# A change to a kernel

A Trainium2 kernel in raw Bass. Each change is traced through the code before it is run; then its result is given, and at the end why.

## The inputs

From the reference program:

~~~python
kernel_name = 'mk_decoder_preln_d4_seqx_r8_9e10e4'
~~~

The reference program's inputs, by name, type and shape:

~~~text
x: float32 [4, 256, 128]
ctx_768: float32 [4, 512, 96]
mask_BxS2_bk0: bool [4, 512]
L0_attn_W: float32 [128, 384]
L0_attn_b: float32 [384]
L0_xattn_Wq: float32 [128, 1024]
L0_xattn_Wk: float32 [96, 1024]
L0_xattn_Wv: float32 [96, 1024]
L0_xattn_Wo: float32 [1024, 128]
L0_xattn_bo: float32 [128]
L0_xattn_q_down: float32 [128, 32]
L0_xattn_q_up: float32 [32, 1024]
L0_xattn_q_alpha: float32 [1]
L0_xattn_k_down: float32 [96, 32]
L0_xattn_k_up: float32 [32, 1024]
L0_xattn_k_alpha: float32 [1]
L0_xattn_v_down: float32 [96, 32]
L0_xattn_v_up: float32 [32, 1024]
L0_xattn_v_alpha: float32 [1]
L0_xattn_o_down: float32 [1024, 32]
L0_xattn_o_up: float32 [32, 128]
L0_xattn_o_alpha: float32 [1]
L0_xattn_Wk_ipa: float32 [96, 1024]
L0_xattn_Wv_ipa: float32 [96, 1024]
L0_ffn_ln1_w: float32 [128]
L0_ffn_ln2_w: float32 [128]
L0_ffn_wqkv: float32 [192, 128]
L0_ffn_wo: float32 [128, 128]
L0_ffn_gate_w: float32 [8, 128]
L0_ffn_w13: float32 [8, 512, 128]
L0_ffn_w2: float32 [8, 128, 256]
L1_attn_Wqkv: float32 [128, 384]
L1_attn_bqkv: float32 [384]
L1_attn_Wout: float32 [128, 128]
L1_attn_bout: float32 [128]
L1_xattn_wq: float32 [128, 128]
L1_xattn_bq: float32 [128]
L1_xattn_wk: float32 [96, 128]
L1_xattn_bk: float32 [128]
L1_xattn_wv: float32 [96, 128]
L1_xattn_bv: float32 [128]
L1_xattn_wo: float32 [128, 128]
L1_xattn_bo: float32 [128]
L1_ffn_W_r: float32 [128, 128]
L1_ffn_W_k: float32 [128, 128]
L1_ffn_W_v: float32 [128, 128]
L1_ffn_mu_r: float32 [128]
L1_ffn_mu_k: float32 [128]
L2_attn_Q: float32 [16, 64, 128]
L2_attn_K: float32 [16, 64, 128]
L2_attn_V: float32 [16, 64, 128]
L2_attn_O: float32 [128, 1024]
L2_xattn_ln_x_g: float32 [96]
L2_xattn_ln_x_b: float32 [96]
L2_xattn_ln_l_g: float32 [128]
L2_xattn_ln_l_b: float32 [128]
L2_xattn_qn_g: float32 [64]
L2_xattn_kn_g: float32 [64]
L2_xattn_Wq: float32 [128, 128]
L2_xattn_Wkv: float32 [256, 96]
L2_xattn_Wlkv: float32 [256, 128]
L2_xattn_Wo: float32 [128, 128]
L2_xattn_bo: float32 [128]
L2_ffn_w_gate: float32 [352, 128]
L2_ffn_w_up: float32 [352, 128]
L2_ffn_w_down: float32 [128, 352]
L3_attn_Wq: float32 [128, 64]
L3_attn_Wk: float32 [128, 64]
L3_attn_Wv: float32 [128, 128]
L3_xattn_w_q: float32 [128, 1024]
L3_xattn_w_kv: float32 [96, 2048]
L3_xattn_w_out: float32 [1024, 128]
L3_xattn_b_out: float32 [128]
L3_ffn_Wqkv: float32 [6, 128, 3072]
L3_ffn_q_scale: float32 [6, 64]
L3_ffn_k_scale: float32 [6, 64]
L3_ffn_Wo: float32 [6, 1024, 128]
L3_ffn_ln_g: float32 [6, 128]
L3_ffn_ln_b: float32 [6, 128]
L3_ffn_W1: float32 [6, 128, 682]
L3_ffn_b1: float32 [6, 682]
L3_ffn_W2: float32 [6, 341, 128]
L3_ffn_b2: float32 [6, 128]
~~~

## The kernel

This version passes the check below. Parts that the changes do not touch are left out, as marked.

~~~python
from contextlib import ExitStack
import numpy as np
import concourse.bass as bass
from concourse import mybir
F32 = mybir.dt.float32
BF16 = mybir.dt.bfloat16
U8 = mybir.dt.uint8
I32 = mybir.dt.int32
ALU = mybir.AluOpType
ACT = mybir.ActivationFunctionType
AX = mybir.AxisListType
P = 128
B, N, D = 4, 256, 128
T = B * N
NT = T // P
QT = N // P
M, C = 512, 96
MT = B * M // P
KT = M // P
BANK = 512
H, DH = 16, 64
HS = D // H
PAIRS = H // 2
# ... lines 24 to 31 left out
DEPTH, GLU, WINDOW, QK_SCALE = 6, int(D * 4 * 2 / 3), 32, 8.0
KEYS = DH + WINDOW
# ... lines 34 to 37 left out
        self.sem, self.base, self.per, self.step = sem, base, per, step
# ... lines 39 to 56 left out
    def __init__(self, engine, mm, out, after=(), stored=0):
        self.engine, self.mm, self.out, self.after, self.stored = engine, mm, out, after, stored
# ... lines 59 to 67 left out
def decoder(nc, a, out):
    ctx = ExitStack()
    with ctx:
# ... lines 71 to 77 left out
        def copy(engine, dst, src, scale=1.0):
# ... lines 79 to 96 left out
        ident16 = sb("ident16", [P, P], BF16)
# ... lines 98 to 126 left out
        def columns(c0, c1=None):
# ... lines 128 to 140 left out
        def chunk_block(chunks, n=0, iters=1, tag=""):
# ... lines 142 to 145 left out
            with ps("bank", [P, slots, BANK]) as bank, nc.Block() as block:
                @block.tensor
                def _(pe):
                    for j, c in enumerate(chunks):
                        for e, k in emptied_before(chunks, j, slots):
                            pe.wait_ge(emptied[e].sem, emptied[e].at(n, k))
                        c.mm(bank[:, j % slots, :]).then_inc(filled.sem, 1)
                def empty(eng, e):
                    for j, c in enumerate(chunks):
                        if c.engine == e:
                            eng.wait_ge(filled.sem, filled.at(n, j + 1))
                            c.out(bank[:, j % slots, :]).then_inc(emptied[e].sem, 1)
# ... lines 158 to 163 left out
        def keep_warm(bank, times=WARM):
# ... lines 165 to 181 left out
            with ps("bank", [P, 4, BANK]) as bank, nc.Block() as block:
# ... lines 183 to 255 left out
        def attention(units, head=(), wide=1):
# ... lines 257 to 259 left out
            G = len(turns[0])
# ... lines 261 to 266 left out
            maxed = signal("max_ready", U)
            exped = signal("probs_ready", U)
# ... lines 269 to 273 left out
            with ExitStack() as inner:
# ... lines 275 to 281 left out
                def _(pe):
# ... lines 283 to 288 left out
                    for s in range(U + lag_v):
                        if s < U:
                            pe.wait_ge(exped.sem, exped.at(0, max(0, s - slots + 1)))
                            units[s].scores(scores[:, s % slots, :]).then_inc(scored.sem, 1)
                        t = s - 2
                        if 0 <= t < U:
                            pe.wait_ge(exped.sem, exped.at(0, t + 1))
# ... lines 296 to 327 left out
                def _(act):
                    empty(act, "act")
                    for s in range(U + 2):
                        if s < U:
                            nk = units[s].nk
                            act.wait_ge(maxed.sem, maxed.at(0, s + 1))
                            act.wait_ge(flipped.sem, flipped.at(0, max(0, s - 2) * G))
                            nc.scalar.activation(probs[:, s % 3, 0:nk], scores[:, s % slots, 0:nk], ACT.Exp,
                                                 bias=negmax[:, s:s + 1], accum_out=rowsum[:, s:s + 1]).then_inc(exped.sem, 1)
# ... lines 337 to 339 left out
                def _(dve):
                    empty(dve, "dve")
                    for s in range(U + lag_v):
                        if s < U:
                            nk = units[s].nk
                            dve.wait_ge(scored.sem, scored.at(0, s + 1))
                            nc.vector.tensor_reduce(negmax[:, s:s + 1], scores[:, s % slots, 0:nk], AX.X, ALU.max,
                                                    negate=True).then_inc(maxed.sem, 1)
                        t = s - 2
                        if 0 <= t < U:
                            dve.wait_ge(exped.sem, exped.at(0, t + 1))
# ... lines 351 to 358 left out
        def mm_T(w, srcT, c0, k=P, m=P, cols_n=HALF):
            return lambda o: nc.tensor.matmul(o[0:m, 0:cols_n], w, srcT[0:k, c0:c0 + cols_n], start=True, stop=True)
        def mm_tok(srcT, w, t0, k=P, m=D, bias=None, tiles=4):
            def f(o):
                if bias is not None:
                    row = bias.rearrange("p (o m) -> p o m", o=1).to_broadcast([1, tiles, m])
# ... lines 365 to 389 left out
        def out_chunks(first, acc, w, bias=None):
# ... lines 391 to 443 left out
        def quads(kind, v_quads, vbias=None):
# ... lines 445 to 449 left out
            S = len(steps)
            scored, maxed = signal("unit_scored", 2 * S), signal("unit_maxed", 2 * S)
            exped = signal("unit_exped", 4 * S)
# ... lines 453 to 460 left out
            with ExitStack() as inner:
                q_more = inner.enter_context(nc.sbuf_tensor(kind + "_q_more", [P, 2, T], F32))
                turned_more = inner.enter_context(nc.sbuf_tensor(kind + "_turned_more", [P, 4, BANK], F32))
                pr = inner.enter_context(nc.sbuf_tensor(kind + "_probs", [P, 3 * GROUP, BANK], F32))
# ... lines 465 to 470 left out
                def rows_of(i):
                    return slice(i * RANK, (i + 1) * RANK)
# ... lines 473 to 485 left out
                def _(pe):
                    for s in range(S + VALUES):
                        for half in range(2):
                            pair = (2 * half, 2 * half + 1)
                            if s < S:
# ... lines 491 to 493 left out
                                if s:
                                    pe.wait_ge(exped.sem, exped.at(0, 4 * (s - 1) + 2 * half + 2))
# ... lines 496 to 499 left out
                                if not cross:
                                    m, c0 = mask_of(qt)
# ... lines 502 to 539 left out
                def _(act):
                    nc.scalar.activation(q_of(1), qT[:, 0, :], ACT.Copy, scale=quad_mask[:, 1:2]).then_inc(cut["act"].sem, 1)
                    for s in range(S + VALUES):
                        for half in range(2):
                            if 0 <= s - TURN < S:
                                move_turned(act, 0, s - TURN, half)
                            if s < S:
                                nk = nk_of(steps[s][2])
                                act.wait_ge(maxed.sem, maxed.at(0, 2 * s + half + 1))
                                if s >= 3:
                                    act.wait_ge(flipped.sem, flipped.at(0, 4 * (s - 3) + 2 * half + 2))
                                for i in (2 * half, 2 * half + 1):
                                    c = s % 3 * GROUP + i
                                    nc.scalar.activation(probs_of(s, i)[:, 0:nk], scores[:, i, 0:nk], ACT.Exp, bias=negmax[:, c:c + 1],
                                                         accum_out=rowsum[:, c:c + 1]).then_inc(exped.sem, 1)
                        v = s - VALUES
                        if 0 <= v < S and steps[v][1] == QUADS - 1:
# ... lines 557 to 559 left out
                            own, done = outT[:, t * P:(t + 1) * P], heads[:, qt, 0:P]
# ... lines 561 to 563 left out
                def _(pool):
                    nc.gpsimd.tensor_tensor(q_of(2), qT[:, 0, :], quad_mask[:, 2:3].to_broadcast([P, T]), ALU.mult).then_inc(cut["pool"].sem, 1)
                    for s in range(S):
                        nk = nk_of(steps[s][2])
                        pool.wait_ge(inverted.sem, inverted.at(0, s + 1))
                        for half in range(2):
                            c = s % 3 * GROUP + 2 * half
                            own = pr[:, c:c + 2, 0:nk]
# ... lines 572 to 574 left out
                def _(dve):
                    for j in (0, 3):
                        nc.vector.tensor_scalar(q_of(j), qT[:, 0, :], quad_mask[:, j:j + 1], None, ALU.mult).then_inc(cut["dve"].sem, 1)
                    for s in range(S + TURN):
                        if 1 <= s <= S:
                            dve.wait_ge(exped.sem, exped.at(0, 4 * s))
                            nc.vector.reciprocal(columns_of(rowinv, s - 1), columns_of(rowsum, s - 1)).then_inc(inverted.sem, 1)
                        for half in range(2):
                            if s < S:
                                nk, c = nk_of(steps[s][2]), s % 3 * GROUP + 2 * half
                                dve.wait_ge(scored.sem, scored.at(0, 2 * s + half + 1))
                                nc.vector.tensor_reduce(negmax[:, c:c + 2], scores[:, 2 * half:2 * half + 2, 0:nk], AX.X, ALU.max,
                                                        negate=True).then_inc(maxed.sem, 1)
                            if 0 <= s - TURN < S:
                                move_turned(dve, 1, s - TURN, half)
        def quad_values(v_quads, engine, o, t0, n=4):
            dealt = o[:, 0:n * D].rearrange("p (t i j d) -> p t i j d", t=n, i=4, j=4)
            for j in range(4):
                own = v_quads[:, j, t0:t0 + n, :].rearrange("p t (i j d) -> p t i j d", i=4, j=4)
# ... lines 594 to 620 left out
        def paired(kind, ins, w_o, pr, ipa=False):
# ... lines 622 to 627 left out
            U = 4 * GROUPS
# ... lines 629 to 631 left out
            where = {v.name: j for j, v in enumerate(ins)}
# ... lines 633 to 635 left out
            maxed = signal("unit_maxed", U, PAIRS)
            exped = signal("unit_exped", U, PAIRS)
# ... lines 638 to 672 left out
            with ExitStack() as inner:
# ... lines 674 to 693 left out
                def _(pe):
                    def wait_in(n, name):
                        e = chunks[where[name]].engine
                        pe.wait_ge(in_emptied[e].sem, in_emptied[e].at(n, emptied_to(where[name], e)))
# ... lines 698 to 705 left out
                    def step(s, i, live):
                        pair, g, qt = half_at(s, 0, live)
                        if pair is not None:
# ... lines 709 to 713 left out
                            pe.wait_ge(exped.sem, exped.at(n, 4 * (g - 1) + 2 * qt + 2))
                            nk, t = nk_of(qt), QT * g + qt
                            k0 = g * (M if cross else N)
                            for h in range(2):
                                rows = pair_rows(h)
                                last = nc.tensor.matmul(scores[:, 2 * qt + h, 0:nk], qM[rows, 0, t * P:(t + 1) * P], kT[rows, k0:k0 + nk],
# ... lines 720 to 722 left out
                            if not cross:
                                for h in range(2):
                                    nc.tensor.matmul(scores[:, 2 * qt + h, nk - P:nk], ident16[:, :], masks16[:, CAUSAL, :],
# ... lines 726 to 733 left out
                        for p, part in enumerate(parts):
                            pair, g = part_at(s, TURN, p, live)
                            if pair is not None:
                                n = i + pair
                                pe.wait_ge(shared.sem, shared.at(n, 4 * g + 4))
                                for h in range(2):
                                    pe.wait_ge(moved[h].sem, moved[h].at(n, NP_ * g + p))
                                    c0 = 0
                                    for j, q0 in part:
                                        for qt in range(q0, QT):
                                            last = nc.tensor.transpose(flip[:, h, c0:c0 + P], pr[:, slot(g, qt, h), j * P:(j + 1) * P],
                                                                       ident[:, :])
                                            c0 += P
                                    last.then_inc(flipped.sem, 1)
                        fill(s, i, live, True)
                        for p, part in enumerate(parts):
                            pair, g = part_at(s, VALUES, p, live)
                            if pair is not None:
# ... lines 752 to 759 left out
                                c0, v0 = 0, g * (KT if cross else QT)
                                for j, q0 in part:
                                    w = (QT - q0) * P
                                    for h in range(2):
                                        rows = pair_rows(h)
                                        last = nc.tensor.matmul(heads[rows, q0 * P:QT * P], V[:, v0 + j, rows], turned[:, 2 * p + h, c0:c0 + w],
                                                                start=(j == 0), stop=(j == parts[-1][-1][0]))
                                    c0 += w
# ... lines 768 to 770 left out
                def _(act):
                    def step(s, i, live):
                        pair, g, qt = half_at(s, 0, live)
                        if pair is not None:
                            n, nk = i + pair, nk_of(qt)
                            act.wait_ge(flipped.sem, flipped.at(n, FLIPS * (g - GROUPS + 1)))
                            for h in range(2):
                                u = 4 * g + 2 * qt + h
                                act.wait_ge(maxed.sem, maxed.at(n, u + 1))
                                for w, (k0, k1) in enumerate(((0, nk - IPA), (nk - IPA, nk)) if ipa else ((0, nk),)):
                                    last = nc.scalar.activation(pr[:, slot(g, qt, h), k0:k1], scores[:, 2 * qt + h, k0:k1], ACT.Exp,
                                                                bias=negmax[:, u * tail + w:u * tail + w + 1],
                                                                accum_out=rowsum[:, u * tail + w:u * tail + w + 1])
                                last.then_inc(exped.sem, 1)
# ... lines 785 to 795 left out
                def _(pool):
                    def step(s, i, live):
                        pair, g, qt = half_at(s, 1, live)
                        if pair is not None:
                            n, nk = i + pair, nk_of(qt)
                            pool.wait_ge(inverted.sem, inverted.at(n, 2 * g + qt + 1))
                            for h in range(2):
                                u = 4 * g + 2 * qt + h
                                for w, (k0, k1) in enumerate(((0, nk - IPA), (nk - IPA, nk)) if ipa else ((0, nk),)):
                                    own = pr[:, slot(g, qt, h), k0:k1]
                                    last = nc.gpsimd.tensor_tensor(own, own, rowinv[:, u * tail + w:u * tail + w + 1].to_broadcast([P, k1 - k0]), ALU.mult)
# ... lines 807 to 809 left out
                def _(dve):
                    def step(s, i, live):
                        pair, g, qt = half_at(s, 1, live)
                        if pair is not None:
                            n, u = i + pair, 4 * g + 2 * qt
                            dve.wait_ge(exped.sem, exped.at(n, u + 2))
# ... lines 816 to 818 left out
                        if pair is not None:
                            n, nk = i + pair, nk_of(qt)
                            for h in range(2):
                                u = 4 * g + 2 * qt + h
                                dve.wait_ge(scored.sem, scored.at(n, u + 1))
                                for w, (k0, k1) in enumerate(((0, nk - IPA), (nk - IPA, nk)) if ipa else ((0, nk),)):
                                    last = nc.vector.tensor_reduce(negmax[:, u * tail + w:u * tail + w + 1],
                                                                   scores[:, 2 * qt + h, k0:k1], AX.X, ALU.max, negate=True)
                                last.then_inc(maxed.sem, 1)
# ... lines 828 to 837 left out
        def setup():
# ... lines 839 to 843 left out
            with nc.Block() as block:
                @block.vector
                def _(dve):
                    nc.vector.tensor_copy(ident16[:, :], ident[:, :]).then_inc(made.sem, 1)
# ... lines 848 to 890 left out
        def l0_xattn():
            sub = ExitStack()
            with kept, sub:
# ... lines 894 to 897 left out
                pair_probs = sbl("probs", [P, 4 * B, BANK])
# ... lines 899 to 916 left out
                for j, nm in enumerate("qkv"):
                    downT, up, k = low[nm]
                    for c in range(0, H * DH, BANK):
                        chunks.append(Chunk("dve", lambda o, downT=downT, up=up, k=k, c=c: nc.tensor.matmul(
                                                o[0:k, :], downT[:, 0:k], up[:, c:c + BANK], start=True, stop=True),
                                            lambda o, nm=nm, j=j, k=k, c=c: nc.vector.scalar_tensor_tensor(
                                                w_of[nm][0:k, c:c + BANK], o[0:k, :], cols[0:k, 4 + j:5 + j],
                                                w_of[nm][0:k, c:c + BANK], ALU.mult, ALU.add)))
# ... lines 925 to 933 left out
                def keys(o, b, n):
                    own = slice(n * D, (n + 1) * D)
                    nc.tensor.matmul(o[:, 0:M - IPA], w_of["k"][0:C, own], ctxT[0:C, b * M:(b + 1) * M - IPA], start=True, stop=True)
                    return nc.tensor.matmul(o[:, M - IPA:M], wki_all[:, own], ctxT[0:C, (b + 1) * M - IPA:(b + 1) * M],
                                            start=True, stop=True)
                def vals(o, b, n):
                    own = slice(n * D, (n + 1) * D)
                    for q in range(KT - 1):
                        nc.tensor.matmul(o[:, q * D:(q + 1) * D], ctxT[0:C, b * M + q * P:b * M + (q + 1) * P],
                                         w_of["v"][0:C, own], start=True, stop=True)
                    nc.tensor.matmul(o[:, (KT - 1) * D:KT * D], org[:, b, :], w_of["v"][0:C, own], start=True, stop=False)
                    return nc.tensor.matmul(o[:, (KT - 1) * D:KT * D], img[:, b, :], wvi_all[:, own], start=False, stop=True)
                paired("cross", arrivals(w_of["q"], w_of["k"], w_of["v"], DH ** -0.5, True, keys, vals, kdepth=C, src=ctxT, k_engine="dve"), w_o,
                       pair_probs, ipa=True)
                add_row(x, brow[0:1, 0:D])
        def add_row(acc, row):
            chunk_block([Chunk("dve", (lambda o: [nc.tensor.matmul(o[:, q * D:(q + 1) * D], ones[0:1, :], row, start=True,
# ... lines 951 to 953 left out
        def l0_ffn():
# ... lines 955 to 957 left out
            with sub:
# ... lines 959 to 1005 left out
                first = []
                for k in range(2):
                    first.append((w13[:, k, :], a["L0_ffn_w13T"][:, k * 2 * FFN:(k + 1) * 2 * FFN], w_in[k]))
                    first.append((w2[:, k, :, :], a["L0_ffn_w2T"][:, k * 2 * D:(k + 1) * 2 * D].rearrange("p (f d) -> p f d", f=2), w2_in[k]))
                norm(xin, NT, D, z, xnT, rms=True, gain=columns(1), begin=first)
# ... lines 1011 to 1019 left out
        def experts(gate, w13, w2, w_in, w2_in):
            sub = ExitStack()
            with sub:
# ... lines 1023 to 1034 left out
                silu = sbl("silu", [P, 2, BANK])
# ... lines 1036 to 1044 left out
                exped = signal("gate_exp", 1)
                with nc.Block() as block:
                    @block.vector
                    def _(dve):
# ... lines 1049 to 1054 left out
                        then(nc.vector.tensor_reduce(room[:, :, :], logit[:, :, :], AX.X, ALU.max))
                        then(nc.vector.tensor_tensor(logit[:, :, :], logit[:, :, :], wide(room), ALU.subtract))
                        dve.wait_ge(exped.sem, exped.at(0, 1))
                        then(nc.vector.tensor_reduce(total[:, :, :], prob[:, :, :], AX.X, ALU.add))
# ... lines 1059 to 1065 left out
                        then(nc.vector.tensor_reduce(room[:, :, :], above[:, :, :], AX.X, ALU.add))
# ... lines 1067 to 1079 left out
                    def _(act):
                        act.wait_ge(step.sem, step.at(0, 2))
                        nc.scalar.activation(prob[:, :, :], logit[:, :, :], ACT.Exp).then_inc(exped.sem, 1)
# ... lines 1083 to 1103 left out
                with ps("gu", [P, 2, 2, BANK]) as gu, ps("eo", [P, 2, BANK]) as eo, \
# ... lines 1105 to 1263 left out
        def wide(stage, kdepth, kind, qs, src, bias=None):
            stack, w_q, w_k, w_v, w_o = held[stage + "_buffers"]
            with stack:
                pair_probs = stack.enter_context(nc.sbuf_tensor(stage + "_probs", [P, 4 * B, BANK], F32))
# ... lines 1268 to 1275 left out
        def l2_xattn():
            sub = ExitStack()
            with sub:
# ... lines 1279 to 1332 left out
                with nc.Block() as block:
# ... lines 1334 to 1338 left out
                    def _(dve):
                        for c in range(PIECES):
                            nc.vector.tensor_reduce(norms[:, c * groups:(c + 1) * groups], piece(squares, c), AX.X,
# ... lines 1342 to 1379 left out
        def l2_ffn():
            sub = ExitStack()
            with sub:
# ... lines 1383 to 1410 left out
                def quantize(v, width):
# ... lines 1412 to 1416 left out
                    with nc.Block() as block:
# ... lines 1418 to 1421 left out
                        def _(dve):
# ... lines 1423 to 1429 left out
                            then(nc.vector.tensor_reduce(amax[:, 0:nb], blocks(mag), AX.X, ALU.max))
# ... lines 1431 to 1486 left out
        def l3_attn():
# ... lines 1488 to 1491 left out
            attention(self_units(lambda h, t: qT[0:DQ, 0, t * P:(t + 1) * P], lambda h, k0, w: kT[0:DQ, k0:k0 + w],
                                 lambda h, t, i: V[:, t, :], add_store, "causal", 1, D),
                      head=self_chunks(qs=float(DQ) ** -0.5, m=DQ))
        def l3_ffn():
            sub = ExitStack()
            with sub:
# ... lines 1498 to 1500 left out
                INNER = H * DH
                GT = [P, P, GLU - 2 * P]
                rope = sbl("rope", [P, 3, QT, 2, INNER])
                sin_parts = sbl("sin_parts", [P, 4, BANK])
                squares = sbl("squares", [P, 2, 2, BANK])
                vals, mid = sbl("vals", [P, 3, QT, INNER]), sbl("vals_between", [P, 2, INNER])
# ... lines 1507 to 1512 left out
                HB = BANK // DH
# ... lines 1514 to 1516 left out
                qk_T = sbl("qk_T", [P, 2, 2, N])
                probs = sbl("probs", [P, 3, 4 * (KEYS + DH)])
                flat_p = sbl("probs_turned", [P, 3, BANK])
                maxima, sums, inverse = sbl("negmax", [P, 4, 4]), sbl("sums", [P, 4, 4]), sbl("inverse", [P, 4, 4])
                late = sbl("late", [P, 2, P])
                window, window16 = sbl("window", [P, 4 * KEYS]), sbl("window16", [P, 4 * KEYS], BF16)
# ... lines 1523 to 1529 left out
                first = [(by_part(w_qkv[:, :])[:, :, c * BANK:(c + 1) * BANK], by_part(p("Wqkv")[0])[:, :, c * BANK:(c + 1) * BANK], qkv_in[c])
                         for c in range(2)]
                norm(x, NT, D, xin, loads=wanted, begin=first, clear=probs[:, :, :])
                made = signal("window_made", 4)
                with nc.Block() as block:
                    @block.vector
                    def _(dve):
                        nc.vector.tensor_copy(window16[:, :], window[:, :]).then_inc(made.sem, 1)
# ... lines 1538 to 1542 left out
                stream(p, GT, qkv_in, (rope, sin_parts, squares, vals, mid), (w_qkv, w_out, w1, w2, vec), (qk_rows, sines, cosines, sin_table, cos_table),
                       (head_sums, head_inv, head_temp), (ln_inv, ln_shift, ln_temp), (qk_T, probs, flat_p, maxima, sums, inverse, window16),
# ... lines 1545 to 1570 left out
        def stream(p, GT, qkv_in, rows, weights, tables, heads_norm, ln, softmax, ffn):
            rope, sin_parts, squares, vals, mid = rows
# ... lines 1573 to 1576 left out
            qk_T, probs, flat_p, maxima, sums, inverse, window16 = softmax
            late, znT, gelu, acts = ffn
            INNER, HB, BLOCKS, QB = H * DH, BANK // DH, 4, N // 4
            JOBS, PER = DEPTH * B, PAIRS
            G, S = JOBS * PER, JOBS * 4
            SHIFT, PROJ = -10, -8
            SCALE, TURN, FLIP, VALUES = 2, 1, 2, 3
# ... lines 1584 to 1589 stand in the diff
            rooted = signal("net_norms_rooted", ROOT_OPS * S // 2)
            tabled = signal("net_tabled", 3 * DEPTH)
            mid_in = [signal(f"net_between_in_{i}", 2, S // 8, 16) for i in range(4)]
            scaled, turned = signal("net_scaled", G), signal("net_turned", G)
            copied = {e: signal(f"net_copied_{e}", G // 2) for e in ENG}
            scored, maxed, exped = signal("net_scored", G), signal("net_maxed", G), signal("net_exped", G)
# ... lines 1596 to 1624 left out
            def rows_of(h):
                return slice(h * DH, (h + 1) * DH)
            def cols_of(c):
                return slice(c * D, (c + 1) * D)
            def half_cols(c):
                return slice(c * BANK, (c + 1) * BANK)
# ... lines 1631 to 1637 stand in the diff
            def until_copied(eng, g):
                if g >= 0:
                    e = ENG[g % 2]
                    eng.wait_ge(copied[e].sem, copied[e].at(0, g // 2 + 1))
            finished, sent = signal("net_finished", B), signal("net_sent", B, step=16)
            with ps("bank", [P, 8, BANK]) as bank, nc.Block() as block:
                qk_bank = (bank[:, 0, :], bank[:, 1, :])
# ... lines 1645 to 1654 stand in the diff
                        own = p("Wqkv")[l].rearrange("p (s n) -> p s n", s=3)[:, :, half_cols(c)]
                        sp.dma_start(w_qkv[:, :].rearrange("p (s n) -> p s n", s=3)[:, :, half_cols(c)], own).then_inc(qkv_in[c].sem, 16)
                    def out_weights_in(l):
                        sp.dma_start(w_out[:, :, :], p("Wo")[l].rearrange("(c p) d -> p c d", p=P)).then_inc(out_in.sem, 16)
                    def ffn_weights_in(l):
                        one = lambda w: w[l:l + 1, :]
# ... lines 1661 to 1669 left out
                    for s in TICKS:
                        j = at_tick(s, PROJ + 4, 4, S // 2)
                        if j is not None:
                            m, c = divmod(j, 2)
                            own = half_cols(c)
                            sp.wait_ge(v_copied.sem, v_copied.at(0, 2 * j + 2))
                            until(sp, summed, PER * (m - 2) + 4 * c + 4)
                            sp.dma_start(mid[0:WINDOW, m % 2, own], vals[P - WINDOW:P, m % 3, 0, own]).then_inc(mid_in[j % 4].sem, 16)
                            sp.dma_start(mid[WINDOW:P, m % 2, own], vals[0:P - WINDOW, m % 3, 1, own]).then_inc(mid_in[j % 4].sem, 16)
# ... lines 1679 to 1694 left out
                def _(pe):
# ... lines 1696 to 1699 left out
                    for s in TICKS:
                        g = s - VALUES
                        if 0 <= g < G:
                            m, c = group(g)
                            pe.wait_ge(moved.sem, moved.at(0, g + 1))
                            if c % 4 == 0:
                                j = g // 4
# ... lines 1707 to 1731 stand in the diff
                            m, c, t = step_of(u)
                            l, b = job(m)
                            if u % 4 == 0:
                                pe.wait_ge(shift_lower.sem, shift_lower.at(0, m + 1))
                                pe.wait_ge(shift_upper.sem, shift_upper.at(0, m + 1))
                            if b == 0 and t == 0:
                                pe.wait_ge(qkv_in[c].sem, qkv_in[c].at(l, 1))
                            until(pe, parted, 2 * u - 1)
# ... lines 1740 to 1742 left out
                        if u is not None:
                            m, c, t = step_of(u)
                            l, b = job(m)
                            own = xnT[:, (QT * b + t) * P:(QT * b + t + 1) * P]
                            until(pe, parted, 2 * u)
                            nc.tensor.matmul(qk_bank[1], own, w_qkv[:, INNER + c * BANK:INNER + (c + 1) * BANK],
                                             start=True, stop=True).then_inc(k_filled.sem, 1)
                            until(pe, stored, min(G, s - VALUES + 1))
                            until(pe, v_copied, u)
                            nc.tensor.matmul(v_bank, own, w_qkv[:, 2 * INNER + c * BANK:2 * INNER + (c + 1) * BANK],
# ... lines 1753 to 1765 left out
                        if 0 <= g < G:
                            pe.wait_ge(shared.sem, shared.at(0, g + 1))
                            until(pe, moved, g)
                            for w in range(BLOCKS):
                                c0 = turned_from(w)
                                last = nc.tensor.transpose(flip_bank[:, w * P:(w + 1) * P], probs[:, g % 3, c0:c0 + P], ident[:, :])
# ... lines 1772 to 1786 left out
                        if n is not None:
                            l, b = job(n)
                            first, second = (xin[:, QT * b + q, half:D] for q in range(QT))
                            pe.wait_ge(out_added.sem, out_added.at(0, n + 1))
                            take_spare()
                            nc.tensor.matmul(spare[:, 0:half], late[:, 0, :], first, start=True, stop=True)
                            nc.tensor.matmul(spare[:, half:D], late[:, 0, :], second, start=True, stop=False)
                            nc.tensor.matmul(spare[:, half:D], late[:, 1, :], first, start=False, stop=True).then_inc(late_made.sem, 1)
                            held = [(late_moved, n + 1)]
                        m = at_tick(s, SHIFT, PER, JOBS)
                        if m is not None:
                            l, b = job(m)
                            until(pe, down_added, m - B + 1)
# ... lines 1800 to 1851 left out
                def _(act):
                    def square(u, s, filled):
                        act.wait_ge(filled.sem, filled.at(0, u + 1))
                        until(act, reduced, u - 1)
                        nc.scalar.activation(squares[:, u % 2, s, :], qk_bank[s], ACT.Square).then_inc(squared.sem, 1)
                    for s in TICKS:
# ... lines 1858 to 1866 left out
                        if u is not None:
# ... lines 1868 to 1870 left out
                            copy("act", vals[:, m % 3, t, half_cols(c)], v_bank).then_inc(v_copied.sem, 1)
                        n = at_tick(s, LATE, PER, JOBS)
                        if n is not None:
                            l, b = job(n)
                            own = slice(QT * b, QT * (b + 1))
                            act.wait_ge(out_added.sem, out_added.at(0, n + 1))
                            copy("act", z[:, own, 0:half], xin[:, own, 0:half]).then_inc(low_moved.sem, 1)
                        n = at_tick(s, ZT, PER, JOBS)
                        if n is not None:
                            l, b = job(n)
                            act.wait_ge(ln_shifted.sem, ln_shifted.at(0, n + 1))
                            for q in range(QT):
                                own = z[:, QT * b + q, :]
                                affine("act", own, own, ln_inv[:, q:q + 1], ln_shift[:, q:q + 1]).then_inc(normed.sem, 1)
                        g = s
                        if 0 <= g < G:
# ... lines 1887 to 1893 stand in the diff
                        if 0 <= g < G and g % 2 == 0:
                            act.wait_ge(turned.sem, turned.at(0, g + 1))
                            until(act, scored, g - 1)
                            copy("act", qk_T[:, g % 2, :, :].rearrange("p s n -> p (s n)"), turn_bank).then_inc(copied["act"].sem, 1)
                        m = at_tick(s, SHIFT, PER, JOBS)
                        if m is not None:
# ... lines 1900 to 1910 left out
                        if n is not None:
                            act.wait_ge(gates_made.sem, gates_made.at(0, n + 1))
                            until(act, gated_up, 3 * n)
# ... lines 1914 to 1923 left out
                def _(pool):
# ... lines 1925 to 1932 left out
                    def add_parts(u, s):
                        m, c, t = step_of(u)
                        own = rope[:, m % 3, t, s, half_cols(c)]
                        pool.wait_ge(parted.sem, parted.at(0, 2 * u + s + 1))
                        nc.gpsimd.tensor_tensor(own, own, sin_parts[:, (2 * u + s) % 4, :], ALU.add).then_inc(added.sem, 1)
                    make_tables(0)
                    for s in TICKS:
                        g = s - 1
                        if 0 <= g < G:
                            pool.wait_ge(inverted.sem, inverted.at(0, g + 1))
                            part = inverse[:, g % 4, :].rearrange("p (w o) -> p w o", o=1).to_broadcast([P, BLOCKS, KEYS])
                            nc.gpsimd.tensor_tensor(prob_blocks(g), prob_blocks(g), part, ALU.mult).then_inc(shared.sem, 1)
# ... lines 1945 to 1948 left out
                        if 0 <= g < G:
# ... lines 1950 to 1953 left out
                            own = rope[:, m % 3, :, :, cols_of(c)].rearrange("p t s (h d) -> p (t s) h d", d=DH)
                            factor = head_inv[:, j % 2, :].rearrange("p (ts h o) -> p ts h o", ts=4, o=1)[:, :, 2 * (c % 4):2 * (c % 4) + 2, :]
                            nc.gpsimd.tensor_tensor(own, own, factor.to_broadcast([P, 4, 2, DH]), ALU.mult).then_inc(scaled.sem, 1)
# ... lines 1957 to 1970 left out
                def _(dve):
                    def part(u, s):
# ... lines 1973 to 1980 left out
                        until(dve, added, 2 * u + s - 3)
# ... lines 1982 to 1999 left out
                        nc.vector.scalar_tensor_tensor(ln_shift[:, :], meanvar[:, 0:QT, 0], -1.0, ln_inv[:, :], ALU.mult, ALU.mult).then_inc(ln_shifted.sem, 1)
                    for s in TICKS:
                        g = s - 1
                        if 0 <= g < G:
                            dve.wait_ge(exped.sem, exped.at(0, g + 1))
                            nc.vector.reciprocal(inverse[:, g % 4, :], sums[:, g % 4, :]).then_inc(inverted.sem, 1)
# ... lines 2006 to 2012 stand in the diff
                            k = GT[2]
                            if b == 0:
                                dve.wait_ge(ffn_in.sem, ffn_in.at(l, FFN_LOADS))
                            dve.wait_ge(both_made.sem, both_made.at(0, n + 1))
                            dve.wait_ge(gelued.sem, gelued.at(0, n + 1))
# ... lines 2018 to 2026 left out
                        if 0 <= g < G:
                            dve.wait_ge(flipped.sem, flipped.at(0, g + 1))
                            until(dve, summed, g - 2)
                            copy("dve", flat_p[:, g % 3, :], flip_bank).then_inc(moved.sem, 1)
                        g = s + TURN
                        if 0 <= g < G and g % 2 == 1:
                            dve.wait_ge(turned.sem, turned.at(0, g + 1))
                            until(dve, scored, g - 1)
                            copy("dve", qk_T[:, g % 2, :, :].rearrange("p s n -> p (s n)"), turn_bank).then_inc(copied["dve"].sem, 1)
                        u = at_tick(s, PROJ + 2, 2, S)
                        if u is not None:
                            j = u // 2
                            dve.wait_ge(squared.sem, squared.at(0, 2 * u + 2))
                            until(dve, rooted, ROOT_OPS * (j - 2) + 1)
                            nc.vector.tensor_reduce(head_sums[:, j % 2, u % 2 * 2 * HB:(u % 2 + 1) * 2 * HB],
                                                    squares[:, u % 2, :, :].rearrange("p s (h d) -> p (s h) d", d=DH), AX.X,
                                                    ALU.add).then_inc(reduced.sem, 1)
                        n = at_tick(s, OUT, PER, JOBS)
                        if n is not None:
                            l, b = job(n)
                            own = xin[:, QT * b:QT * (b + 1), :]
                            dve.wait_ge(out_made.sem, out_made.at(0, n + 1))
                            nc.vector.tensor_tensor(own, own, spare[:, 0:N].rearrange("p (t d) -> p t d", t=QT), ALU.add).then_inc(out_added.sem, 1)
# ... lines 2050 to 2075 left out
                        if n is not None:
                            l, b = job(n)
                            own = xin[:, QT * b:QT * (b + 1), :]
                            dve.wait_ge(down_made.sem, down_made.at(0, n + 1))
                            nc.vector.tensor_tensor(own, own, spare[:, 0:N].rearrange("p (t d) -> p t d", t=QT), ALU.add).then_inc(down_added.sem, 1)
                            if l == DEPTH - 1:
                                res = x[:, QT * b:QT * (b + 1), :]
                                dve.wait_ge(down_added.sem, down_added.at(0, n + 1))
                                nc.vector.tensor_tensor(res, res, own, ALU.add).then_inc(finished.sem, 1)
# ... lines 2085 to 2105 left out
    "unit_scored", "unit_maxed", "unit_exped", "pair_inverted", "unit_shared", "heads_moved", "unit_flipped", "unit_moved_act", "unit_moved_dve",
    "unit_summed", "in_filled", "in_emptied_act", "in_emptied_dve", "out_filled",
    "out_emptied",
)
def constants():
    f = np.float32
# ... lines 2112 to 2118 stand in the diff
            if d % width < half:
                r[d + half, d] = -1.0
            else:
                r[d - half, d] = 1.0
        return r
    def angles(width):
        inv = (f(1.0) / f(10000.0) ** (np.arange(0, width, 2, dtype=f) / f(width))).astype(f)
        ang = np.arange(N, dtype=f)[:, None] * inv[None, :]
        return np.concatenate([ang, ang], 1).astype(f)
    a8, a64 = angles(HS), angles(DH)
    half = np.arange(0, DH, 2, dtype=f)
    base = ((half + f(0.4 * DH)) / f(1.4 * DH)).astype(f)
    power = ((np.arange(N, dtype=f) - f(N // 2)) / f(WINDOW // 2)).astype(f)
    scale = (base[None, :] ** power[:, None]).astype(f)
    scale = np.concatenate([scale, scale], 1)
    tile = lambda t: np.ascontiguousarray(np.tile(t.T, (P // t.shape[1], 1))).astype(f)
    sign = np.where(np.arange(DH) < DH // 2, f(-1), f(1))
    sides = (scale * f(QK_SCALE), f(1.0) / scale)
    sines = np.stack([np.sin(a64) * c * sign for c in sides], 1).astype(f)
    sines = sines.reshape(QT, P, 2 * DH).transpose(1, 0, 2)
    cosines = np.stack([np.cos(a64) * c for c in sides], 1).astype(f)
    cosines = cosines.reshape(QT, P, 2 * DH).transpose(1, 0, 2)
    return {
        "c_ident": np.eye(P, dtype=f),
        "c_masks": np.where(keep, f(0), f(NEG)).astype(f),
        "c_late": np.stack([np.eye(P, k=1, dtype=f), np.eye(P, k=1 - P, dtype=f)], 1),
        "c_window": np.where(keep_window, f(0), f(NEG)).astype(f),
        "c_quad_mask": (np.arange(P)[:, None] % (4 * HS) // HS == np.arange(4)[None, :]).astype(f),
        "c_rot8": rotation(HS),
        "c_cos8": tile(np.cos(a8)), "c_sin8": tile(np.sin(a8)),
        "c_sines": np.ascontiguousarray(sines),
        "c_cosines": np.ascontiguousarray(cosines),
    }
def laid_out(inp):
    g = {k: np.asarray(v) for k, v in inp.items()}
    t = lambda m: np.ascontiguousarray(m.T)
# ... lines 2155 to 2158 left out
    kv = lambda r: t(np.repeat(wqkv[r:r + 32].reshape(4, 1, HS, D), 4, axis=1).reshape(D, D))
    o["L0_ffn_wqT"], o["L0_ffn_wkT"], o["L0_ffn_wvT"] = t(wqkv[0:D]), kv(D), kv(D + 32)
    o["L0_ffn_woT"], o["L0_ffn_gate_wT"] = t(o.pop("L0_ffn_wo")), t(o.pop("L0_ffn_gate_w"))
    o["L0_ffn_w13T"] = np.ascontiguousarray(o.pop("L0_ffn_w13").transpose(2, 0, 1).reshape(D, EXPERTS * 2 * FFN))
    w2 = o.pop("L0_ffn_w2")
    o["L0_ffn_w2T"] = np.ascontiguousarray(w2.transpose(2, 0, 1).reshape(2, P, EXPERTS, D).transpose(1, 2, 0, 3).reshape(P, EXPERTS * 2 * D))
    for nm in "rkv":
        o[f"L1_ffn_W_{nm}T"] = t(o.pop(f"L1_ffn_W_{nm}"))
    for nm in "QKV":
        o[f"L2_attn_{nm}T"] = t(o.pop(f"L2_attn_{nm}").reshape(H * DH, D))
# ... lines 2169 to 2176 left out
    b1c = np.zeros((DEPTH, P, 6), b1.dtype)
# ... lines 2178 to 2182 left out
    scales = np.stack([o.pop("L3_ffn_q_scale"), o.pop("L3_ffn_k_scale")], 1).reshape(DEPTH * 2, DH)
    o["L3_ffn_qk_scale"] = scales.reshape(1, DEPTH * 2 * DH)
    o["mask_BxS2_bk0"] = o["mask_BxS2_bk0"].reshape(1, B * M)
    return o
def kernel(**inputs):
# ... lines 2188 to 2191 left out
    for name, v in {**laid_out(inputs), **constants()}.items():
        v = np.ascontiguousarray(v)
# ... lines 2194 to 2199 left out
~~~

## The check

Each version is built for the chip and then run in the instruction-level simulator with its race detector on. The run must end, and the outputs must be finite and agree with the reference within bounds. A version can fail by a data race, a semaphore race, a deadlock, NaN or inf, wrong values, a read of memory that it has not written, or a refusal by the build. The simulator fills memory that was never written with NaN and refuses most reads of bytes that still belong to an earlier tile.

## Change 1, to the kernel above

~~~diff
--- before.py
+++ after.py
@@ -1584,6 +1584,7 @@
             OUT, LATE, ZT, GATES, BOTH, UPS, DOWN = 12, 13, 15, 16, 17, 18, 19
             TICKS = range(SHIFT, PER * (JOBS - 1) + DOWN + 1)
             half = D // 2
+            HALF_BANK = BANK // 2
             q_filled, k_filled, v_filled = signal("net_q_filled", S), signal("net_k_filled", S), signal("net_v_filled", S)
             squared, parted, added = signal("net_squared", 2 * S), signal("net_parted", 2 * S), signal("net_parts_added", 2 * S)
             reduced, v_copied = signal("net_reduced", S), signal("net_v_copied", S)
@@ -1631,7 +1632,7 @@
             def prob_blocks(g):
                 return probs[:, g % 3, :].rearrange("p (w k) -> p w k", w=BLOCKS)[:, :, 0:KEYS]
             def turned_from(w):
-                return (KEYS + DH) * w + (WINDOW, -WINDOW, 0, -WINDOW)[w]
+                return (KEYS + DH) * w - (WINDOW if w % 2 else 0)
             def until(eng, sig, count):
                 if count > 0:
                     eng.wait_ge(sig.sem, sig.at(0, count))
@@ -1645,10 +1646,9 @@
                 turn_bank, flip_bank = bank[:, 3, :], bank[:, 6, :]
                 heads, v_bank = bank[:, 7, 0:N], bank[:, 7, :]
                 spare = bank[:, 2, :]
-                def score_bank(g):
-                    return bank[:, 4 + g % 2, 0:BLOCKS * KEYS]
                 def score_blocks(g):
-                    return score_bank(g).rearrange("p (w k) -> p w k", w=BLOCKS)
+                    c0 = g % 2 * HALF_BANK
+                    return bank[:, 4:6, c0:c0 + 2 * KEYS].rearrange("p h (r k) -> p h r k", r=2)
                 @block.sync
                 def _(sp):
                     def weights_in(l, c):
@@ -1707,25 +1707,32 @@
                                 pe.wait_ge(mid_in[j % 4].sem, mid_in[j % 4].at(j // 4, 2))
                             until(pe, stored, g)
                             until(pe, v_copied, values_in)
-                            given = flat_p[:, g % 3, :].rearrange("p (w h q) -> p w h q", w=BLOCKS, h=2)
-                            for w0, w1_, own in ((0, 2, vals[:, m % 3, 0, :]), (2, 3, mid[:, m % 2, :]), (3, 4, vals[:, m % 3, 1, :])):
+                            given = flat_p[:, g % 3, :].rearrange("p (h r a q) -> p h r a q", h=2, r=2, a=2)
+                            for w0, w1_, r0, r1, a, own in ((0, 2, 0, 2, 0, vals[:, m % 3, 0, :]), (2, 3, 0, 1, 1, mid[:, m % 2, :]),
+                                                            (3, 4, 1, 2, 1, vals[:, m % 3, 1, :])):
                                 for h in range(2):
                                     last = nc.tensor.matmul(heads[rows_of(h), w0 * QB:w1_ * QB], own[:, c * D + h * DH:c * D + (h + 1) * DH],
-                                                            given[:, w0:w1_, h, :], start=True, stop=True)
+                                                            given[:, h, r0:r1, a, :], start=True, stop=True)
                             last.then_inc(summed.sem, 1)
                         g = s
                         if 0 <= g < G:
                             until_copied(pe, g)
                             until(pe, exped, g - 1)
-                            nc.tensor.matmul(score_bank(g), ident16[:, :], window16[:, :], start=True, stop=False)
-                            for w in range(BLOCKS):
-                                k0 = max(0, w * QB - WINDOW)
-                                first = w * KEYS + (WINDOW if w == 0 else 0)
+                            c0 = g % 2 * HALF_BANK
+                            for a in range(2):
                                 for h in range(2):
-                                    last = nc.tensor.matmul(bank[rows_of(h), 4 + g % 2, first:(w + 1) * KEYS],
-                                                            qk_T[rows_of(h), g % 2, 0, w * QB:(w + 1) * QB],
-                                                            qk_T[rows_of(h), g % 2, 1, k0:(w + 1) * QB],
-                                                            start=False, stop=(w == BLOCKS - 1))
+                                    nc.tensor.matmul(bank[rows_of(a), 4 + h, c0:c0 + 2 * KEYS], ident16[rows_of(h), rows_of(h)],
+                                                     window16[rows_of(h), a * 2 * KEYS:(a + 1) * 2 * KEYS], start=True, stop=False)
+                            for r in range(2):
+                                for a in range(2):
+                                    w = 2 * a + r
+                                    k0 = max(0, w * QB - WINDOW)
+                                    n = (w + 1) * QB - k0
+                                    for h in range(2):
+                                        last = nc.tensor.matmul(bank[rows_of(a), 4 + h, c0 + r * KEYS:c0 + r * KEYS + n],
+                                                                qk_T[rows_of(h), g % 2, 0, w * QB:(w + 1) * QB],
+                                                                qk_T[rows_of(h), g % 2, 1, k0:k0 + n],
+                                                                start=False, stop=(r == 1))
                             last.then_inc(scored.sem, 1)
                         u = at_tick(s, PROJ, 2, S)
                         if u is not None:
@@ -1887,7 +1894,7 @@
                             act.wait_ge(maxed.sem, maxed.at(0, g + 1))
                             until(act, flipped, g - 2)
                             for w in range(BLOCKS):
-                                last = nc.scalar.activation(prob_blocks(g)[:, w, :], score_blocks(g)[:, w, :], ACT.Exp,
+                                last = nc.scalar.activation(prob_blocks(g)[:, w, :], score_blocks(g)[:, w // 2, w % 2, :], ACT.Exp,
                                                             bias=maxima[:, g % 4, w:w + 1], accum_out=sums[:, g % 4, w:w + 1])
                             last.then_inc(exped.sem, 1)
                         g = s + TURN
@@ -2006,7 +2013,8 @@
                         g = s
                         if 0 <= g < G:
                             dve.wait_ge(scored.sem, scored.at(0, g + 1))
-                            nc.vector.tensor_reduce(maxima[:, g % 4, :], score_blocks(g), AX.X, ALU.max, negate=True).then_inc(maxed.sem, 1)
+                            nc.vector.tensor_reduce(maxima[:, g % 4, :].rearrange("p (h r) -> p h r", h=2), score_blocks(g), AX.X, ALU.max,
+                                                    negate=True).then_inc(maxed.sem, 1)
                         n = at_tick(s, BOTH + 1, PER, JOBS)
                         if n is not None:
                             l, b = job(n)
@@ -2112,7 +2120,8 @@
     i, j = np.arange(P)[:, None], np.arange(P)[None, :]
     keep = np.stack([j <= i, j >= i], 1)
     key, row, blk = np.arange(KEYS)[None, None, :], (np.arange(P) % DH)[:, None, None], np.arange(4)[None, :, None]
-    keep_window = ((row <= key) & (key <= row + WINDOW) & ((blk > 0) | (key >= WINDOW))).reshape(P, 4 * KEYS)
+    behind = key - np.where(blk > 0, WINDOW, 0)
+    keep_window = ((row - WINDOW <= behind) & (behind <= row)).reshape(P, 4 * KEYS)
     def rotation(width):
         r, half = np.zeros((P, P), f), width // 2
         for d in range(P):
~~~

### Trace

1. The hunks in order.
   - `HALF_BANK = BANK // 2` is 256.
   - `turned_from` changes which probs columns are transposed.
   - `score_bank` goes. `score_blocks` becomes a view of banks 4 and 5, columns `c0 = g % 2 * 256` to c0+192, split as (h, r).
   - The value matmuls re-index `flat_p` as (h r a q).
   - The score matmuls put head h in bank 4+h, query half a on partitions 64a, and block w = 2a+r at column r*96.
   - The exp reads `[:, w // 2, w % 2, :]`.
   - The reduce writes `maxima` as (h r).
   - The host constant `keep_window` moves block 0's keys to column 0.
   - No semaphore or wait changes.

2. Mask and score columns. For w=0, k0=0 and n=64, so keys 0..63 stand at columns 0..63. Columns 64..95 get only the mask. With blk=0, `behind` = key, and `behind <= row` fails for key >= 64, so those columns hold NEG. For w=1, 2, 3, k0=32, 96, 160 and n=96, and `behind` = key-32 gives row <= key <= row+32, as before. The identity slice `ident16[rows_of(h), rows_of(h)]` is a 64x64 identity, and `window16` rows repeat modulo 64, so partitions 64a receive blocks 2a and 2a+1. The columns agree.

3. Does a `start=True` erase another open group? Each start clears bank 4+h over the two quadrants of a. The four starts cover four distinct (bank, quadrant pair) regions and all precede the accumulating matmuls. Group g-1's matmuls were issued earlier on the same queue, and the Trainium skill's TensorE page says matmuls complete in program order. Only bits are cleared, so finished scores of g-1 survive. Row tile h writes only bank 4+h, so two row tiles never share a bank. This closes.

4. Do transposed probabilities meet the right values? Prob block i = 2h+r is 160 wide, with 96 keys and 64 padding columns; `clear=probs[:, :, :]` is passed to the norm before the loop. The starts are 0, 128, 320, 448, and the last read ends at 576 of 640.
   - r=0, a=0: partition k is key k, matching `vals[:, m % 3, 0, :]`.
   - r=0, a=1: partition k is key 96+k, and `mid` holds tokens 96..223.
   - r=1: 32 padding columns precede. For a=0, partition p is key p. For a=1 it is key 128+p, in `vals[:, m % 3, 1, :]`.

   The (h r a q) view of `flat_p` follows, since transposed columns are partitions 64a+q. The tuples select blocks 0 and 1 (r 0..1, a 0), block 2 (r 0, a 1) and block 3 (r 1, a 1). The values agree.

5. Softmax operands. The reduce input is [128, 2, 2, 96], the output [128, 2, 2], so column 2h+r of `maxima` matches index w in the exp. `inverse` and `sums` use the same index. VectorE has one PSUM input and writes fp32 to SBUF. All bytes read in columns 0..191 of the half come from the mask matmuls.

6. Bank ownership. Previously group g used bank 4 + g%2, so consecutive groups were in different banks. Now g=0 uses columns 0..191 of both banks and g=1 columns 256..447 of the same banks, on the same partitions. The bytes are disjoint, but the Trainium skill's PSUM page says that two engines on one bank and quadrant collide even at disjoint columns. Does anything order the scores of g after both readers of g-1?

7. The waits ahead of scores g are `until_copied(pe, g)` and `until(pe, exped, g - 1)`. For g=1 the second has count 0 and waits for nothing; for g=101 it asks for 100, which is the exp of group 99. Neither value covers the exp of g-1.

8. Even g, say 100: `copied["act"]` is incremented by the ACT copy at tick 99, behind exp(99) in the same ACT program. ACT is a strict FIFO queue, and exp(99) itself waited `maxed` 100, so reduce(99) is also done. The suspicion closes for even g.

9. Odd g, say 101: `copied["dve"]` is incremented at DVE tick 100. In that tick reduce(100) precedes the copy, so the DVE reader is behind it. The copy waits `scored` 100 and `turned` 102, neither of which includes exp(100). Exp(100) starts after `maxed` 101, from that same reduce, so ACT reads banks 4 and 5 in four instructions while PE is free to write scores 101 there.

10. Can another PE wait cover exp(100)? The value part waits `moved` for g-3 and `stored`; transposes of group g-2 in the previous tick wait `shared` for g-2. None includes g-1. `v_copied` is an ACT signal, and the exact tick of the ACT copy is left out, so it might give an order in mid-run. It cannot at the end: S=96 and the printed start PROJ=-8 with stride 2 puts the last projection near tick 182, while scores run to g=191. For g=191 there is no v copy left behind exp(190). The remaining periodic ACT signals (such as `low_moved` and `normed`) stand before the exp of their own tick or recur every 8 ticks, so they do not cover every odd g. The wait is missing there.

11. A second pair follows from the same layout: reduce(101) waits only `scored` 102, so DVE may read banks 4 and 5 while ACT is still in exp(100). The PSUM page counts read against read between two engines as a collision too.

12. Weighing: the data layout, masks, values and accumulation bits hold, so wrong values are not expected from arithmetic. The new fault is the sharing of banks 4 and 5 by consecutive groups under waits that were sized for two separate banks. PE writes of an odd group against the exp of the even group before it have no ordering, and the timing puts them together, since both are released after the same reduce. The forecast is a PSUM bank conflict; the remaining doubt is whether the check reports disjoint columns of one bank.

Verdict before the run: it fails with a data race (chance of passing: 30 in 100).

### Result

The version failed with a data race.

~~~text
PsumBankConflict: PSUM bank conflict (core 0): PE WRITE(bank_68) and the earlier Activation READ(bank_68) both use PSUM bank 4, partitions 0-31, and nothing orders them: the earlier instruction is Activation instruction #1668 and engine PE is only synchronized with Activation instructions through #1666.
Prior Instruction I-30141 : ACT Activation out=[dt.float32@net_probs_set+160:[[1920, 128], [1, 96]], dt.float32@net_sums_set+1:[[16, 128], [1, 1]]] in=[dt.float32@bank_68_set+2144:[[4096, 128], [1, 96]], dt.float32@net_negmax_set+1:[[16, 128], [1, 1]], 1, 0] func=ActivationFunctionType.Exp 
Current Instruction I-21466 :  PE Matmult wait:S[net_copied_dve]>=1 out=[dt.float32@bank_68_set+2304:[[4096, 64], [1, 192]]] in=[dt.bfloat16@net_window16_set:[[384, 64], [1, 192]], dt.bfloat16@ident16_set:[[128, 64], [1, 64]]] start_tensor_calc=True stop_tensor_calc=False tile_size=(64, 64) tile_position=(0, 0) 
~~~

## Why change 1 failed

Another version passed the same check. Against the failing version:

~~~diff
--- before.py
+++ after.py
@@ -1584,7 +1584,6 @@
             OUT, LATE, ZT, GATES, BOTH, UPS, DOWN = 12, 13, 15, 16, 17, 18, 19
             TICKS = range(SHIFT, PER * (JOBS - 1) + DOWN + 1)
             half = D // 2
-            HALF_BANK = BANK // 2
             q_filled, k_filled, v_filled = signal("net_q_filled", S), signal("net_k_filled", S), signal("net_v_filled", S)
             squared, parted, added = signal("net_squared", 2 * S), signal("net_parted", 2 * S), signal("net_parts_added", 2 * S)
             reduced, v_copied = signal("net_reduced", S), signal("net_v_copied", S)
@@ -1647,8 +1646,7 @@
                 heads, v_bank = bank[:, 7, 0:N], bank[:, 7, :]
                 spare = bank[:, 2, :]
                 def score_blocks(g):
-                    c0 = g % 2 * HALF_BANK
-                    return bank[:, 4:6, c0:c0 + 2 * KEYS].rearrange("p h (r k) -> p h r k", r=2)
+                    return bank[:, 4:6, 0:2 * KEYS].rearrange("p h (r k) -> p h r k", r=2)
                 @block.sync
                 def _(sp):
                     def weights_in(l, c):
@@ -1717,11 +1715,10 @@
                         g = s
                         if 0 <= g < G:
                             until_copied(pe, g)
-                            until(pe, exped, g - 1)
-                            c0 = g % 2 * HALF_BANK
+                            until(pe, exped, g)
                             for a in range(2):
                                 for h in range(2):
-                                    nc.tensor.matmul(bank[rows_of(a), 4 + h, c0:c0 + 2 * KEYS], ident16[rows_of(h), rows_of(h)],
+                                    nc.tensor.matmul(bank[rows_of(a), 4 + h, 0:2 * KEYS], ident16[rows_of(h), rows_of(h)],
                                                      window16[rows_of(h), a * 2 * KEYS:(a + 1) * 2 * KEYS], start=True, stop=False)
                             for r in range(2):
                                 for a in range(2):
@@ -1729,7 +1726,7 @@
                                     k0 = max(0, w * QB - WINDOW)
                                     n = (w + 1) * QB - k0
                                     for h in range(2):
-                                        last = nc.tensor.matmul(bank[rows_of(a), 4 + h, c0 + r * KEYS:c0 + r * KEYS + n],
+                                        last = nc.tensor.matmul(bank[rows_of(a), 4 + h, r * KEYS:r * KEYS + n],
                                                                 qk_T[rows_of(h), g % 2, 0, w * QB:(w + 1) * QB],
                                                                 qk_T[rows_of(h), g % 2, 1, k0:k0 + n],
                                                                 start=False, stop=(r == 1))
~~~

The message names group 1's first mask matmul, I-21466: PE writes bank 4 from column 256 (2304 - 2048) after `net_copied_dve` >= 1. The earlier reader is I-30141, group 0's exp of block w=1, at columns 96 to 191 of bank 4.

The failing version puts both groups in banks 4 and 5, split only by `c0 = g % 2 * HALF_BANK`, but keeps `until(pe, exped, g - 1)`. For g=1 the count is 0, so nothing is waited for. `until_copied(pe, g)` needs only the DVE copy of tick 0. That copy stands behind reduce(0), and reduce(0) also releases exp(0). So PE and ACT may work in bank 4 together.

In the first kernel the same wait sufficed because `bank[:, 4 + g % 2, ...]` gave consecutive groups different banks.

The repair's `until(pe, exped, g)` makes PE wait for exp(g-1), which itself waited for reduce(g-1). This is a cure.

The deciding rule, that disjoint columns do not help, is on the skill's PSUM page and agrees with the message. That page measures a TensorE write against a ScalarE read on one bank and quadrant as `PSUM_COLLISION`, status 1004, with mostly wrong reads. A chip would be harmed whenever the two overlap in time; not run there.

The trace in hindsight. The forecast was right. Steps 6, 7 and 9 decided it; step 7's "count 0" for g=1 is the case reported.

Step 11 is false: "reduce(101) waits only `scored` 102". At tick 101 the DVE first runs its `g = s - 1` branch, `dve.wait_ge(exped.sem, exped.at(0, g + 1))`, which is 101 and covers exp(100). No second fault exists there, and that DVE wait stands in the passing version too.

Step 10's "transposes of group g-2 in the previous tick" rests on a left-out line; with `FLIP` = 2 it is likely g-3, which covers even less. Its search of ACT signals also relied on left-out lines, as did step 4's zero padding.

The result settles step 12's doubt: disjoint columns of one bank are reported.

To carry over. When a change moves alternating PSUM buffers from separate banks into column halves of the same banks, recheck each wait that allowed two groups in flight. The writer must wait for the previous group's last reader, starting with the first trips where a count of 0 waits for nothing.
